# GNN attention layer: issue count of the edge-mask scatters across the projection phases, with a completeness assertion before the mask is read back

A Trainium2 kernel in Tile, reviewed for correctness before it was run.

## The reference

~~~python
import numpy as np
import jax
import jax.numpy as jnp
def _softmax(x, axis=-1):
    return jax.nn.softmax(x, axis=axis)
def _gelu(x):
    return jax.nn.gelu(x, approximate=True)
def _silu(x):
    return jax.nn.silu(x)
def _sigmoid(x):
    return jax.nn.sigmoid(x)
def _layernorm(x, axis=-1, eps=1e-05):
    m = jnp.mean(x, axis=axis, keepdims=True)
    v = jnp.var(x, axis=axis, keepdims=True)
    return (x - m) / jnp.sqrt(v + eps)
def _scatter_add(tgt, idx, src, axis=0):
    return tgt.at[idx].add(src)
def _segment_sum(src, seg, n):
    return jax.ops.segment_sum(src, seg, n)
kernel_name = 'mk_gnn_preln_d1_gnn_r8_733625'
def setup_inputs(seed: int=0):
    np.random.seed(seed)
    _w = jnp.asarray
    def _rec_inputs():
        import jax
        import jax.numpy as jnp
        _gk = jax.random.key(seed)
        x = -0.0005963 + 1.001 * jax.random.normal(jax.random.fold_in(_gk, 1), (384, 1024), jnp.float32)
        _s = jax.random.randint(jax.random.fold_in(_gk, 2), (3072,), 0, 384, jnp.int32)
        _d = jax.random.randint(jax.random.fold_in(_gk, 3), (3072,), 0, 384, jnp.int32)
        _loop = jnp.arange(384, dtype=jnp.int32)
        src = jnp.concatenate([_s, _d, _loop])
        dst = jnp.concatenate([_d, _s, _loop])
        _o = jnp.argsort(dst, stable=True)
        src = src[_o]
        dst = dst[_o]
        edge_type_5 = jax.random.randint(jax.random.fold_in(_gk, 12), (6528,), 0, 5, jnp.int32)
        return (x, src, dst, edge_type_5)
    x, src, dst, edge_type_5 = _rec_inputs()
    def _L0_gnn_setup():
        import jax, jax.numpy as jnp
        import numpy as np
        N = 384
        E = 12288
        IN_F = 1024
        OUT_F = 1024
        H = 16
        D = OUT_F // H
        NUM_ETYPES = 4
        def _build_mask(edge_index, edge_type, edge_type_weights, dtype):
            src, dst = (edge_index[0], edge_index[1])
            w = jax.nn.softplus(edge_type_weights)
            mask = jnp.full((N, N), -jnp.inf, dtype=dtype)
            mask = mask.at[src, dst].set(w[edge_type - 1])
            diag = jnp.diagonal(mask)
            idx = jnp.arange(N)
            mask = mask.at[idx, idx].set(jnp.where(jnp.isneginf(diag), w[3], diag))
            return mask
        key = jax.random.key(seed)
        ks = jax.random.split(key, 20)
        p = lambda k, shape: jax.random.normal(k, shape, dtype=jnp.float32) * 0.02
        return {'x': jax.random.normal(ks[0], (N, IN_F), dtype=jnp.float32), 'edge_index': jax.random.randint(ks[1], (2, E), 0, N), 'edge_type': jax.random.randint(ks[2], (E,), 1, NUM_ETYPES + 1), 'edge_type_weights': jnp.ones((NUM_ETYPES,), jnp.float32) + 0.1 * jax.random.normal(ks[3], (NUM_ETYPES,), dtype=jnp.float32), 'wq': p(ks[4], (OUT_F, IN_F)), 'bq': p(ks[5], (OUT_F,)), 'wk': p(ks[6], (OUT_F, IN_F)), 'bk': p(ks[7], (OUT_F,)), 'wv': p(ks[8], (OUT_F, IN_F)), 'bv': p(ks[9], (OUT_F,)), 'wiq': p(ks[10], (OUT_F, OUT_F)), 'biq': p(ks[11], (OUT_F,)), 'wik': p(ks[12], (OUT_F, OUT_F)), 'bik': p(ks[13], (OUT_F,)), 'wiv': p(ks[14], (OUT_F, OUT_F)), 'biv': p(ks[15], (OUT_F,)), 'wo': p(ks[16], (OUT_F, OUT_F)), 'bo': p(ks[17], (OUT_F,))}
    _L0_gnn_all = _L0_gnn_setup()
    _L0_gnn_in = {k: v for k, v in _L0_gnn_all.items() if k in ('edge_type_weights', 'wq', 'bq', 'wk', 'bk', 'wv', 'bv', 'wiq', 'biq', 'wik', 'bik', 'wiv', 'biv', 'wo', 'bo')}
    del _L0_gnn_all
    return {'x': x, 'src': src, 'dst': dst, 'edge_type_5': edge_type_5, 'L0_gnn_edge_type_weights': _L0_gnn_in['edge_type_weights'], 'L0_gnn_wq': _L0_gnn_in['wq'], 'L0_gnn_bq': _L0_gnn_in['bq'], 'L0_gnn_wk': _L0_gnn_in['wk'], 'L0_gnn_bk': _L0_gnn_in['bk'], 'L0_gnn_wv': _L0_gnn_in['wv'], 'L0_gnn_bv': _L0_gnn_in['bv'], 'L0_gnn_wiq': _L0_gnn_in['wiq'], 'L0_gnn_biq': _L0_gnn_in['biq'], 'L0_gnn_wik': _L0_gnn_in['wik'], 'L0_gnn_bik': _L0_gnn_in['bik'], 'L0_gnn_wiv': _L0_gnn_in['wiv'], 'L0_gnn_biv': _L0_gnn_in['biv'], 'L0_gnn_wo': _L0_gnn_in['wo'], 'L0_gnn_bo': _L0_gnn_in['bo']}
def reference(x, src, dst, edge_type_5, L0_gnn_edge_type_weights, L0_gnn_wq, L0_gnn_bq, L0_gnn_wk, L0_gnn_bk, L0_gnn_wv, L0_gnn_bv, L0_gnn_wiq, L0_gnn_biq, L0_gnn_wik, L0_gnn_bik, L0_gnn_wiv, L0_gnn_biv, L0_gnn_wo, L0_gnn_bo):
    import jax
    import jax.numpy as jnp
    def _L0_gnn_ref(x, edge_index, edge_type, edge_type_weights, wq, bq, wk, bk, wv, bv, wiq, biq, wik, bik, wiv, biv, wo, bo):
        import jax, jax.numpy as jnp
        import numpy as np
        N = 384
        E = 12288
        IN_F = 1024
        OUT_F = 1024
        H = 16
        D = OUT_F // H
        NUM_ETYPES = 4
        def _build_mask(edge_index, edge_type, edge_type_weights, dtype):
            src, dst = (edge_index[0], edge_index[1])
            w = jax.nn.softplus(edge_type_weights)
            mask = jnp.full((N, N), -jnp.inf, dtype=dtype)
            mask = mask.at[src, dst].set(w[edge_type - 1])
            diag = jnp.diagonal(mask)
            idx = jnp.arange(N)
            mask = mask.at[idx, idx].set(jnp.where(jnp.isneginf(diag), w[3], diag))
            return mask
        q = x @ wq.T + bq
        k = x @ wk.T + bk
        v = x @ wv.T + bv
        q2 = (q @ wiq.T + biq).reshape(N, H, D).transpose(1, 0, 2)
        k2 = (k @ wik.T + bik).reshape(N, H, D).transpose(1, 0, 2)
        v2 = (v @ wiv.T + biv).reshape(N, H, D).transpose(1, 0, 2)
        mask = _build_mask(edge_index, edge_type, edge_type_weights, x.dtype)
        scale = 1.0 / np.sqrt(D).astype(np.float32)
        scores = jnp.einsum('hnd,hmd->hnm', q2, k2) * scale + mask[None]
        attn = jax.nn.softmax(scores, axis=-1)
        out = jnp.einsum('hnm,hmd->hnd', attn, v2)
        out = out.transpose(1, 0, 2).reshape(N, OUT_F)
        return out @ wo.T + bo
    edge_index = jnp.stack([src, dst])
    h = jnp.maximum(_layernorm(x, axis=-1), 0.0)
    x = x + _L0_gnn_ref(h, edge_index, edge_type_5, L0_gnn_edge_type_weights, L0_gnn_wq, L0_gnn_bq, L0_gnn_wk, L0_gnn_bk, L0_gnn_wv, L0_gnn_bv, L0_gnn_wiq, L0_gnn_biq, L0_gnn_wik, L0_gnn_bik, L0_gnn_wiv, L0_gnn_biv, L0_gnn_wo, L0_gnn_bo)
    return x
_drawn_inputs = setup_inputs
def setup_inputs(seed=0):
    import zlib
    import numpy as np
    out = dict(_drawn_inputs(seed))
    spreads = {}
    factors = {'L0_gnn_edge_type_weights': 61.398,
     'L0_gnn_wq': 8.0,
     'L0_gnn_bq': 8.0,
     'L0_gnn_wk': 8.0,
     'L0_gnn_bk': 64.0,
     'L0_gnn_bv': 7.187,
     'L0_gnn_wiq': 8.0,
     'L0_gnn_biq': 35.58,
     'L0_gnn_wik': 8.0,
     'L0_gnn_bik': 64.0,
     'L0_gnn_biv': 4.526,
     'L0_gnn_bo': 2.887}
    for name, (base, spread) in spreads.items():
        noise = np.random.default_rng([zlib.crc32(name.encode()), seed]).standard_normal(out[name].shape)
        drawn = base * np.exp(spread * noise) if base else spread * noise
        out[name] = jnp.asarray(drawn.astype(out[name].dtype))
    for name, factor in factors.items():
        out[name] = (out[name] * factor).astype(out[name].dtype)
    return out
~~~

## The kernel before

This version gave wrong values:

~~~text
output 0 (384, 1024): relative error 7.471e-02 (under 2e-2 is asked for); farthest at (312, 659): 0.1966574341058731 for 0.866148829460144
~~~

~~~python
from contextlib import ExitStack
import concourse.bass as bass
import concourse.tile as tile
from concourse import mybir
from concourse.masks import make_identity
from concourse._compat import with_exitstack
F32 = mybir.dt.float32
F32R = mybir.dt.float32r
I32 = mybir.dt.int32
AF = mybir.ActivationFunctionType
OP = mybir.AluOpType
N, D, NT, KT, NP = 384, 1024, 3, 8, 8
E = 6528
EC = E // 128
CELLS = N * N
EPS = 1e-5
@with_exitstack
def gnn_kernel(ctx: ExitStack, tc: tile.TileContext, x, edges, erows, etw, wq, wk, wv, wiq, wik, wiv, wo,
               bcol, biv, bo, out):
    nc = tc.nc
    const = ctx.enter_context(tc.tile_pool(name="const", bufs=1))
    big = ctx.enter_context(tc.tile_pool(name="big", bufs=1))
    wpool = ctx.enter_context(tc.tile_pool(name="wpool", bufs=4))
    work = ctx.enter_context(tc.tile_pool(name="work", bufs=2))
    psum = ctx.enter_context(tc.tile_pool(name="psum", bufs=2, space=bass.MemoryType.PSUM))
    dram = ctx.enter_context(tc.tile_pool(name="dram", bufs=1, space=bass.MemoryType.DRAM))
    ctx.enter_context(tc.manual_schedule())
    def bank(tag):
        return psum.tile([128, 512], F32, tag=tag, name=tag)
    def gtile(tag):
        return big.tile([128, 2, KT, N], F32R, tag=tag, name=tag)
    chunks = [("v", m) for m in range(8)] + [("q", m) for m in range(8)]
    chunks += [("iv", k) for k in range(8)] + [("k", m) for m in range(8)]
    for p in range(8):
        chunks += [("iq", p), ("ik", p)]
    chunks += [("o", k) for k in range(8)]
    W = {"v": wv, "q": wq, "k": wk, "iq": wiq, "ik": wik, "iv": wiv, "o": wo}
    raw, whl = {}, {}
    NCH = len(chunks)
    SPLIT_ENG = {}
    def load(w):
        if w >= NCH:
            return
        n, m = chunks[w]
        raw[w] = wpool.tile([128, D], F32, tag="raw", name="raw", bufs=3)
        nc.sync.dma_start(raw[w], W[n][m])
    def split(w, lo_eng=None, dst=None):
        if w >= NCH:
            return
        if dst is None:
            t = wpool.tile([128, 2, D], F32R, tag="whl", name="whl", bufs=4)
            hi, lo = t[:, 0, :], t[:, 1, :]
        else:
            hi, lo = dst
        whl[w] = (hi, lo)
        nc.scalar.activation(hi, raw[w], AF.Copy)
        (lo_eng or nc.vector).tensor_tensor(lo, raw[w], hi.bitcast(F32), OP.subtract)
    G3 = gtile("g3")
    xall = G3.bitcast(F32).rearrange("p a k n -> p (a k n)")
    xt = [xall[:, t * D:(t + 1) * D] for t in range(NT)]
    xn = [xall[:, (NT + t) * D:(NT + t + 1) * D] for t in range(NT)]
    for t in range(NT):
        nc.sync.dma_start(xt[t], x[t * 128:(t + 1) * 128, :])
    load(0)
    ert = work.tile([128, N], F32, tag="e", name="er", bufs=6)
    er = ert[:EC, :256].bitcast(I32).rearrange("p (a j) -> p a j", a=2)
    nc.sync.dma_start(er, erows)
    ed = const.tile([128, 3 * EC], I32, name="ed")
    nc.sync.dma_start(ed, edges)
    load(1)
    bc = const.tile([128, 40], F32, name="bc")
    nc.sync.dma_start(bc, bcol)
    ew = const.tile([128, 4], F32, name="ew")
    nc.sync.dma_start(ew, etw.partition_broadcast(128))
    load(2)
    ident = const.tile([128, 128], F32, name="ident")
    make_identity(nc, ident)
    upper = const.tile([128, 128], F32, name="upper")
    nc.gpsimd.memset(upper, 1.0)
    nc.gpsimd.affine_select(upper, upper, pattern=[[1, 128]], compare_op=OP.is_gt, fill=0.0, base=0,
                            channel_multiplier=-1)
    epsc = const.tile([128, 1], F32, name="epsc")
    nc.vector.memset(epsc, EPS)
    sq = const.tile([128, 1], F32, name="sq")
    nc.scalar.activation(sq, epsc, AF.Sqrt)
    hT = gtile("g1")
    lnv = [work.tile([128, 8], F32, tag="mv", name="mv", bufs=3) for _ in range(NT)]
    def ln_stats(t):
        st = work.tile([128, 2, 6], F32, tag="bn", name="bn")
        for h in range(2):
            nc.vector.bn_stats(st[:, h, :], xt[t][:, h * 512:(h + 1) * 512])
        nc.vector.bn_aggr(lnv[t][:, 0:2], st)
    def ln_sqrt(t):
        nc.scalar.activation(lnv[t][:, 3:4], lnv[t][:, 1:2], AF.Sqrt, bias=epsc)
    def ln_scale(t):
        mv = lnv[t]
        ve, sd, y, a, b, nb = (mv[:, i:i + 1] for i in range(2, 8))
        nc.vector.tensor_scalar(ve, mv[:, 1:2], EPS, None, op0=OP.add)
        nc.vector.reciprocal(y, sd)
        nc.vector.scalar_tensor_tensor(a, y, y, ve, op0=OP.mult, op1=OP.mult)
        nc.vector.tensor_scalar(a, a, -0.5, 1.5, op0=OP.mult, op1=OP.add)
        nc.vector.tensor_tensor(b, y, a, OP.mult)
        nc.vector.scalar_tensor_tensor(nb, mv[:, 0:1], -1.0, b, op0=OP.mult, op1=OP.mult)
    def ln_norm(t):
        nc.scalar.activation(xn[t], xt[t], AF.Identity, bias=lnv[t][:, 7:8], scale=lnv[t][:, 6:7])
    def ln_transpose(t):
        pss = []
        for half in range(2):
            ps = bank("st"[half])
            for j in range(4):
                k = half * 4 + j
                nc.tensor.transpose(ps[:, j * 128:(j + 1) * 128], xn[t][:, k * 128:(k + 1) * 128], ident)
            pss.append(ps)
        return pss
    def ln_hi(t, half, ps):
        hi = hT[:, 0, half * 4:half * 4 + 4, t * 128:(t + 1) * 128]
        nc.scalar.activation(hi, ps.rearrange("p (k n) -> p k n", k=4), AF.Relu)
    def ln_lo(t, half, ps):
        hi = hT[:, 0, half * 4:half * 4 + 4, t * 128:(t + 1) * 128]
        lo = hT[:, 1, half * 4:half * 4 + 4, t * 128:(t + 1) * 128]
        nc.vector.scalar_tensor_tensor(lo, ps.rearrange("p (k n) -> p k n", k=4), 0.0, hi.bitcast(F32),
                                       op0=OP.max, op1=OP.subtract)
    for i in range(36):
        ps = bank("g")
        nc.tensor.transpose(ps[:, :128], ident, ident)
    ln_stats(0)
    ln_sqrt(0)
    ln_scale(0)
    ln_stats(1)
    ln_norm(0)
    ln_sqrt(1)
    ln_scale(1)
    ln_stats(2)
    ln_sqrt(2)
    ln_norm(1)
    ln_scale(2)
    p0 = ln_transpose(0)
    ln_hi(0, 0, p0[0])
    ln_norm(2)
    ln_hi(0, 1, p0[1])
    ln_lo(0, 0, p0[0])
    ln_lo(0, 1, p0[1])
    split(0, nc.gpsimd)
    p1 = ln_transpose(1)
    ln_hi(1, 0, p1[0])
    ln_hi(1, 1, p1[1])
    ln_lo(1, 0, p1[0])
    ln_lo(1, 1, p1[1])
    p2 = ln_transpose(2)
    ln_hi(2, 0, p2[0])
    ln_hi(2, 1, p2[1])
    ln_lo(2, 0, p2[0])
    ln_lo(2, 1, p2[1])
    split(1, nc.gpsimd)
    key = const.tile([128, EC], F32, name="key")
    cnt = const.tile([128, EC], F32, name="cnt")
    val = const.tile([128, EC], F32, name="val")
    idx = const.tile([128, EC], I32, name="idx")
    w8 = const.tile([128, 12], F32, name="w8")
    tmpe = ed.bitcast(F32).rearrange("p (a c) -> p a c", a=3)
    dump = const.tile([128, 1], F32, name="dump")
    tabs = [dram.tile([CELLS + 128, 1], F32, name=f"tab{g}") for g in range(2)]
    ma = const.tile([128, NT, N], F32, name="ma")
    krow = dram.tile([EC, 128], F32, name="krow")
    mbt = {}
    SPLITC = 26
    def mask_init():
        nc.vector.tensor_scalar(w8[:, 0:4], ew, 0.0, None, op0=OP.max)
        nc.vector.scalar_tensor_tensor(w8[:, 4:8], ew, -1.0, ew, op0=OP.mult, op1=OP.min)
        nc.scalar.activation(w8[:, 4:8], w8[:, 4:8], AF.Exp)
        nc.scalar.activation(w8[:, 4:8], w8[:, 4:8], AF.Ln, bias=1.0)
        nc.vector.tensor_tensor(w8[:, 4:8], w8[:, 4:8], w8[:, 0:4], OP.add)
        nc.vector.tensor_scalar(w8[:, 4:8], w8[:, 4:8], 8.0, None, op0=OP.mult)
        src, dst, ty = (tmpe[:, i, :] for i in range(3))
        nc.vector.tensor_copy(ed.bitcast(F32), ed)
        nc.vector.scalar_tensor_tensor(key, src, float(N), dst, op0=OP.mult, op1=OP.add)
        nc.vector.tensor_scalar(val, ty, 0.0, w8[:, 7:8], op0=OP.is_equal, op1=OP.mult)
        for i in range(4):
            nc.vector.tensor_scalar(src, ty, float(i + 1), w8[:, 4 + i:5 + i], op0=OP.is_equal, op1=OP.mult)
            nc.vector.tensor_tensor(val, val, src, OP.add)
        nc.gpsimd.iota(dump.bitcast(I32), pattern=[[0, 1]], base=CELLS, channel_multiplier=1)
        nc.vector.tensor_copy(w8[:, 8:9], dump.bitcast(I32))
    def key_rows():
        kr = work.tile([128, N], F32, tag="e", name="kr", bufs=6)
        kf = ert[:EC, :256].rearrange("p (a j) -> p a j", a=2)
        nc.vector.tensor_copy(kf, er)
        nc.vector.scalar_tensor_tensor(kr[:EC, :128], kf[:, 0, :], float(N), kf[:, 1, :], op0=OP.mult, op1=OP.add)
        nc.sync.dma_start(krow, kr[:EC, :128])
    rows = {}
    PA = 9
    sc_order = []
    for i in range(SPLITC):
        sc_order.append(i)
        if SPLITC + i < EC:
            sc_order.append(SPLITC + i)
    def parts(g):
        return [(c0 + g * PA, min(c0 + (g + 1) * PA, c1)) for c0, c1 in ((0, SPLITC), (SPLITC, EC))]
    def key_load(g):
        t = work.tile([128, 2, NT, N], F32R, tag="pt", name="rows")
        rv = t.bitcast(F32).rearrange("p a k n -> p (a k n)")
        for s, (c0, c1) in enumerate(parts(g)):
            dst = rv[:, s * PA * 128:(s * PA + c1 - c0) * 128]
            for c in range(c0, c1):
                rows[c] = rv[:, (s * PA + c - c0) * 128:(s * PA + c - c0 + 1) * 128]
            nc.sync.dma_start(dst, krow[c0:c1, :].rearrange("c j -> (c j)").partition_broadcast(128))
    def mask_tables():
        neg = work.tile([128, N], F32, tag="e", name="neg", bufs=6)
        nc.gpsimd.memset(neg, -1.0)
        nc.gpsimd.memset(ma, -3.0e38)
        for j in range(NT):
            blk = ma[:, j, j * 128:(j + 1) * 128]
            nc.vector.tensor_scalar(blk, ident, 3.0e38, -3.0e38, op0=OP.mult, op1=OP.add)
            nc.vector.scalar_tensor_tensor(blk, ident, w8[:, 7:8], blk, op0=OP.mult, op1=OP.add)
        for g, (m, col) in enumerate(((ma, ma[:, 0, 0:1]), (neg[:, None, :].to_broadcast([128, NT, N]), neg[:, 0:1]))):
            nc.sync.dma_start(tabs[g][:CELLS, :].rearrange("(j p m) o -> p j (m o)", p=128, m=N), m)
            nc.sync.dma_start(tabs[g][CELLS:, :], col)
    def mask_detect(c):
        junk = work.tile([128, 128], mybir.dt.bfloat16, tag="junk", name="junk", bufs=2)
        nc.vector.scalar_tensor_tensor(junk, rows[c], key[:, c:c + 1], upper,
                                       op0=OP.is_equal, op1=OP.mult, accum_out=cnt[:, c:c + 1])
    def mask_index(cs):
        t0 = tmpe[:, 0, cs]
        nc.vector.tensor_scalar(t0, key[:, cs], -1.0, w8[:, 8:9], op0=OP.mult, op1=OP.add)
        nc.vector.scalar_tensor_tensor(t0, cnt[:, cs], 0.5, t0, op0=OP.is_gt, op1=OP.mult)
        nc.vector.tensor_tensor(t0, t0, key[:, cs], OP.add)
        nc.vector.tensor_copy(idx[:, cs], t0)
    def mask_scatter(i):
        c = sc_order[i]
        nc.gpsimd.indirect_dma_start(out=tabs[0 if c < SPLITC else 1],
                                     out_offset=bass.IndirectOffsetOnAxis(ap=idx[:, c:c + 1], axis=0),
                                     in_=val[:, c:c + 1], in_offset=None)
    def mask_finish():
        mbs = work.tile([128, 2, NT, N], F32R, tag="pt", name="mbs")
        mbt["m"], mbt["s"] = mbs[:, 0, :, :].bitcast(F32), mbs[:, 1, :, :].bitcast(I32)
        for g, m in enumerate((ma, mbt["m"])):
            nc.sync.dma_start(m, tabs[g][:CELLS, :].rearrange("(j p m) o -> p j (m o)", p=128, m=N))
    def mask_select():
        nc.vector.tensor_scalar(mbt["s"], mbt["m"], 0.0, None, op0=OP.is_ge)
        nc.vector.copy_predicated(ma, mbt["s"], mbt["m"])
    def mm3(ps, lhi, llo, rhi, rlo, first, last):
        nc.tensor.matmul(ps, lhi, rhi, start=first, stop=False)
        nc.tensor.matmul(ps, lhi, rlo, start=False, stop=False)
        nc.tensor.matmul(ps, llo, rhi, start=False, stop=last)
    def colmm(ps, w, src, k):
        hi, lo = whl[w]
        mm3(ps[:, :N], hi[:, k * 128:(k + 1) * 128], lo[:, k * 128:(k + 1) * 128],
            src[:, 0, k, :], src[:, 1, k, :], k == 0, k == KT - 1)
    def evac(ps, hi, lo, bias):
        nc.scalar.activation(hi, ps[:, :N], AF.Identity, bias=bias)
        nc.vector.scalar_tensor_tensor(lo, ps[:, :N], bias, hi.bitcast(F32), op0=OP.add, op1=OP.subtract)
    w = 0
    pend = []
    def flush():
        while pend:
            pend.pop(0)()
    def slot_head(w):
        load(w + 3)
        flush()
        split(w + 2)
    def proj(src, dst, bidx, extra=None):
        nonlocal w
        for m in range(8):
            slot_head(w)
            ps = bank("g")
            for k in range(KT):
                colmm(ps, w, src, k)
            pend.append(lambda ps=ps, m=m: evac(ps, dst[:, 0, m, :], dst[:, 1, m, :],
                                                bc[:, bidx * 8 + m:bidx * 8 + m + 1]))
            if extra:
                extra(m)
            w += 1
    def extra_v(m):
        if m == 0:
            key_rows()
            key_load(0)
            key_load(1)
            mask_init()
        else:
            detect(m)
    def detect(s):
        if s == 1:
            mask_tables()
        for i in range(5 * (s - 1), min(EC, 5 * s)):
            mask_detect(sc_order[i])
            if i % (2 * PA) == 2 * PA - 1 or i == EC - 1:
                g = i // (2 * PA)
                for c0, c1 in parts(g):
                    mask_index(slice(c0, c1))
                if g == 0:
                    key_load(2)
        if s >= 4:
            scatters(3 if s < 8 else 2)
        if s == 11:
            biv_load()
    def extra_q(m):
        detect(8 + m)
    nsc = [0]
    def scatters(n):
        for _ in range(n):
            if nsc[0] < EC:
                mask_scatter(nsc[0])
                nsc[0] += 1
    bivs = {}
    def biv_load():
        t = work.tile([128, 2, 2, N], F32R, tag="ks", name="bivt")
        bivs["b"] = t.bitcast(F32).rearrange("p a k n -> p (a k n)")[:, 0:D]
        nc.sync.dma_start(bivs["b"], biv.partition_broadcast(128))
    vT = gtile("g2")
    proj(hT, vT, 2, extra_v)
    qT = gtile("g3")
    proj(hT, qT, 0, extra_q)
    vhl = big.tile([128, NT, NP, 4, 64], F32R, tag="g4", name="vhl")
    accs = [bank("stasta"[i]) for i in range(6)]
    for k in range(8):
        slot_head(w)
        hi, lo = whl[w]
        for t in range(NT):
            for h in range(2):
                mm3(accs[t * 2 + h], vT[:, 0, k, t * 128:(t + 1) * 128], vT[:, 1, k, t * 128:(t + 1) * 128],
                    hi[:, h * 512:(h + 1) * 512], lo[:, h * 512:(h + 1) * 512], k == 0, k == KT - 1)
        scatters(2)
        w += 1
    def v2_evac(i):
        t, h = divmod(i, 2)
        tv = work.tile([128, 4, 2, 64], F32, tag="tv", name="tv")
        nc.vector.tensor_tensor(tv.rearrange("p a b c -> p (a b c)"), accs[i], bivs["b"][:, h * 512:(h + 1) * 512], OP.add)
        hi = vhl[:, t, h * 4:h * 4 + 4, 0:4:3, :]
        nc.scalar.activation(hi, tv, AF.Copy)
        nc.vector.tensor_tensor(vhl[:, t, h * 4:h * 4 + 4, 1:3, :], tv, hi.bitcast(F32), OP.subtract)
    def extra_k(m):
        if 0 < m <= 6:
            pend.append(lambda: v2_evac(m - 1))
        if m == 2:
            mask_finish()
        if m == 6:
            pend.append(mask_select)
    kT = gtile("g2")
    proj(hT, kT, 1, extra_k)
    flush()
    ao = gtile("g1")
    stacks = {}
    gps = {}
    def qk_done(w):
        n, p = chunks[w]
        nat = work.tile([128, 2, N], F32R, tag="nat", name="nat", bufs=2)
        evac(gps[w], nat[:, 0, :], nat[:, 1, :], bc[:, (3 if n == "iq" else 4) * 8 + p:(3 if n == "iq" else 4) * 8 + p + 1])
        nf = nat.bitcast(F32)
        if n == "iq":
            qs = work.tile([128, 2, N], F32R, tag="qs", name="qs")
            qf = qs.bitcast(F32)
            nc.sync.dma_start(qf[0:64, 0, :], nf[0:64, 0, :])
            nc.sync.dma_start(qf[64:128, 0, :], nf[0:64, 1, :])
            nc.sync.dma_start(qf[0:64, 1, :], nf[64:128, 1, :])
            nc.sync.dma_start(qf[64:128, 1, :], nf[64:128, 0, :])
            stacks["q", p] = qs
        else:
            ks = work.tile([128, 2, 2, N], F32R, tag="ks", name="ks")
            kf = ks.bitcast(F32)
            for o in range(2):
                for r in range(2):
                    nc.sync.dma_start(kf[r * 64:(r + 1) * 64, o, :, :], nf[o * 64:(o + 1) * 64, :, :])
            stacks["k", p] = ks
    def fill_qk():
        nonlocal w
        lo_sel = 0
        for p in range(8):
            for n in ("iq", "ik"):
                load(w + 3)
                if pendq:
                    pendq.pop(0)()
                split_late(w + 2)
                gps[w] = bank("g")
                src = qT if n == "iq" else kT
                for k in range(KT):
                    colmm(gps[w], w, src, k)
                    yield 3
                pendq.append(lambda w=w: qk_done(w))
                w += 1
        pendq.pop(0)()
    pendq = []
    W0 = 32
    WO = NCH - 8
    def split_late(w2):
        if w2 >= NCH:
            return
        split(w2, nc.gpsimd if w2 % 2 else None)
    otile = {}
    oacc = {}
    def wo_prep(k):
        if k < 2:
            return
        if k == 4:
            otile[0] = gtile("g3").rearrange("p a k n -> p (a k n)")
        if k == 7:
            otile[1] = gtile("g2").rearrange("p a k n -> p (a k n)")
        dst = None
        if k >= 4:
            g, b = otile[0 if k < 7 else 1], (k - 4) * 2048 if k < 7 else 0
            dst = (g[:, b:b + 1024], g[:, b + 1024:b + 2048])
        split(WO + k, None, dst)
    def omm(t, h, k):
        hi, lo = whl[WO + k]
        mm3(oacc[t, h], ao[:, 0, k, t * 128:(t + 1) * 128], ao[:, 1, k, t * 128:(t + 1) * 128],
            hi[:, h * 512:(h + 1) * 512], lo[:, h * 512:(h + 1) * 512], k == 0, k == KT - 1)
    def fill_o():
        for h in range(2):
            oacc[0, h] = bank("g")
        for k in range(7):
            if k < 6:
                wo_prep(k + 2)
            if k + 3 < 8 and k >= 0:
                load_o(k + 3)
            for h in range(2):
                omm(0, h, k)
                yield 4
    def load_o(k):
        if WO + k not in raw:
            load(WO + k)
    st_ps, es, sts, tps, pts, avs, aof = {}, {}, {}, {}, {}, {}, {}
    S = 48
    def do_S(i):
        h, t = divmod(i, 3)
        p, o = divmod(h, 2)
        qs, ks = stacks["q", p], stacks["k", p]
        ps = st_ps[i] = bank("s")
        for s in range(2):
            nc.tensor.matmul(ps[:, :N], qs[:, o, t * 128:(t + 1) * 128], ks[:, o, s, :], start=(s == 0), stop=(s == 1))
    def do_ttr(i):
        t = i % 3
        e = es[i] = work.tile([128, N], F32, tag="e", name="e", bufs=6)
        s = sts[i] = work.tile([128, 4], F32, tag="s", name="s", bufs=8)
        nc.vector.tensor_tensor_reduce(e, st_ps.pop(i)[:, :N], ma[:, t, :], -0.125, 3.0e38, OP.add, OP.min, s[:, 0:1])
    def do_exp(i):
        s = sts[i]
        nc.scalar.activation(es[i], es[i], AF.Exp, bias=s[:, 0:1], scale=-1.0, accum_out=s[:, 1:2])
    def do_norm(i):
        s = sts[i]
        nc.vector.reciprocal(s[:, 2:3], s[:, 1:2])
        nc.gpsimd.tensor_tensor(es[i], es[i], s[:, 2:3].to_broadcast([128, N]), OP.mult)
    def do_T(i):
        ps = tps[i] = bank("t")
        for k in range(3):
            nc.tensor.transpose(ps[:, k * 128:(k + 1) * 128], es[i][:, k * 128:(k + 1) * 128], ident)
    def do_pt(i):
        h, t = divmod(i, 3)
        if t == 0:
            pts[h] = work.tile([128, 2, 3, N], F32R, tag="pt", name="pt")
        hi = pts[h][:, 0, :, t * 128:(t + 1) * 128]
        lo = pts[h][:, 1, :, t * 128:(t + 1) * 128]
        pv = tps.pop(i)[:, :N].rearrange("p (k n) -> p k n", k=3)
        nc.scalar.activation(hi, pv, AF.Copy)
        nc.vector.tensor_tensor(lo, pv, hi.bitcast(F32), OP.subtract)
    def do_A(h):
        p, o = divmod(h, 2)
        ps = avs[h] = bank("a")
        for k in range(3):
            for s in range(2):
                nc.tensor.matmul(ps[:, :N], vhl[:, k, p, 2 * o:2 * o + 2, :], pts[h][:, s, k, :],
                                 start=(k == 0 and s == 0), stop=(k == 2 and s == 1))
    def do_ao(h):
        p, o = divmod(h, 2)
        if o == 0:
            aof[p] = work.tile([128, N], F32, tag="aof", name="aof")
        tmp = work.tile([128, N], F32, tag="aot", name="aot", bufs=1)
        ps = avs.pop(h)
        m, l = slice(o * 64, o * 64 + 64), slice(64 - o * 64, 128 - o * 64)
        nc.scalar.activation(tmp[m, :], ps[l, :N], AF.Copy)
        nc.vector.tensor_tensor(aof[p][m, :], ps[m, :N], tmp[m, :], OP.add)
    def do_aos(h):
        p = h // 2
        nc.scalar.activation(ao[:, 0, p, :], aof[p], AF.Copy)
        nc.gpsimd.tensor_tensor(ao[:, 1, p, :], aof[p], ao[:, 0, p, :].bitcast(F32), OP.subtract)
    LT, LA = 5, 7
    fq = fill_qk()
    fo = fill_o()
    state = {"gen": fq}
    credit = [0.0]
    def fill(n):
        credit[0] += n
        while credit[0] > 0:
            try:
                credit[0] -= next(state["gen"])
            except StopIteration:
                credit[0] = 0.0
                return
    fill(72)
    per_step = 8
    acc = 0.0
    for i in range(S + LA + 4):
        if i < 41:
            fill(per_step // 2)
        elif i == 41:
            fill(999)
            state["gen"] = fo
            wo_prep(0)
        if i >= 42:
            fill(4)
        if i < S:
            do_S(i)
        if i < 41:
            fill(per_step - per_step // 2)
        if 0 <= i - LT < S:
            do_T(i - LT)
        j = i - LA
        if j >= 2 and (j - 2) % 3 == 0 and (j - 2) // 3 < 16:
            do_A((j - 2) // 3)
        if 0 <= i - LT - 1 < S:
            do_pt(i - LT - 1)
        if 0 <= i - 1 < S:
            do_ttr(i - 1)
        if 0 <= i - 2 < S:
            do_exp(i - 2)
        if 0 <= i - 3 < S:
            do_norm(i - 3)
        if j >= 3 and (j - 3) % 3 == 0 and (j - 3) // 3 < 16:
            do_ao((j - 3) // 3)
        if j >= 4 and (j - 4) % 6 == 3:
            do_aos((j - 4) // 3)
    fill(999)
    bot = work.tile([128, 2, 2, N], F32R, tag="ks", name="bot")
    bob = bot.bitcast(F32).rearrange("p a k n -> p (a k n)")[:, 0:D]
    nc.sync.dma_start(bob, bo.partition_broadcast(128))
    xb = []
    for t in range(NT):
        r = wpool.tile([128, D], F32, tag="raw", name="raw", bufs=3)
        nc.sync.dma_start(r, x[t * 128:(t + 1) * 128, :])
        nc.gpsimd.tensor_tensor(r, r, bob, OP.add)
        xb.append(r)
    def finish(t, h):
        y = work.tile([128, 512], F32, tag="tv", name="y")
        nc.vector.tensor_tensor(y, oacc[t, h], xb[t][:, h * 512:(h + 1) * 512], OP.add)
        nc.sync.dma_start(out[t * 128:(t + 1) * 128, h * 512:(h + 1) * 512], y)
    omm(0, 0, 7)
    omm(0, 1, 7)
    finish(0, 0)
    finish(0, 1)
    for i, (t, h) in enumerate(((1, 0), (1, 1), (2, 0), (2, 1))):
        oacc[t, h] = bank("stst"[i])
        for k in range(8):
            omm(t, h, k)
        finish(t, h)
def kernel(x, src, dst, edge_type_5, L0_gnn_edge_type_weights, L0_gnn_wq, L0_gnn_bq, L0_gnn_wk, L0_gnn_bk,
           L0_gnn_wv, L0_gnn_bv, L0_gnn_wiq, L0_gnn_biq, L0_gnn_wik, L0_gnn_bik, L0_gnn_wiv, L0_gnn_biv,
           L0_gnn_wo, L0_gnn_bo):
    import numpy as np
    import concourse.bacc as bacc
    from concourse.bass_utils import run_bass_kernel_spmd
    def rows(w):
        return np.ascontiguousarray(np.asarray(w).reshape(8, 128, 8, 128).transpose(0, 3, 2, 1)).reshape(8, 128, 1024)
    def cols(w):
        return np.ascontiguousarray(np.asarray(w).T).reshape(8, 128, 1024)
    ins = {
        "x": np.asarray(x),
        "edges": np.ascontiguousarray(np.concatenate(
            [np.asarray(a).reshape(EC, 128).T for a in (src, dst, edge_type_5)], axis=1)),
        "erows": np.ascontiguousarray(np.stack([np.asarray(a).reshape(EC, 128) for a in (src, dst)], axis=1)),
        "etw": np.asarray(L0_gnn_edge_type_weights),
        "wq": rows(L0_gnn_wq), "wk": rows(L0_gnn_wk), "wv": rows(L0_gnn_wv),
        "wiq": rows(L0_gnn_wiq), "wik": rows(L0_gnn_wik),
        "wiv": cols(L0_gnn_wiv), "wo": cols(L0_gnn_wo),
        "bcol": np.ascontiguousarray(np.concatenate(
            [np.asarray(b).reshape(8, 128).T for b in (L0_gnn_bq, L0_gnn_bk, L0_gnn_bv, L0_gnn_biq, L0_gnn_bik)],
            axis=1)),
        "biv": np.asarray(L0_gnn_biv), "bo": np.asarray(L0_gnn_bo),
    }
    nc = bacc.Bacc("TRN2", target_bir_lowering=False, num_devices=1)
    arrays, args = {}, []
    for name, a in ins.items():
        arrays[f"in_{name}_dram"] = a
        args.append(nc.dram_tensor(f"in_{name}_dram", a.shape, mybir.dt.from_np(a.dtype), kind="ExternalInput").ap())
    args.append(nc.dram_tensor("out_0_dram", (N, D), F32, kind="ExternalOutput").ap())
    with tile.TileContext(nc) as tc:
        gnn_kernel(tc, *args)
    r = run_bass_kernel_spmd(nc, [arrays], core_ids=[0])
    return r.results[0]["out_0_dram"]
~~~

## The change

The attention mask is built in DRAM by 51 indirect scatters of 128 edges each, issued a few at a time between the projection matmuls so that GpSimd works while TensorE is busy. The change issues three scatters per step instead of two in the `iv` phase, so that every edge column is in a table before `mask_finish` reads the tables back. An assertion in `mask_finish` ties the issue schedule to the number of edge columns.

~~~diff
--- before.py
+++ after.py
@@ -229,8 +229,9 @@
         nc.gpsimd.indirect_dma_start(out=tabs[0 if c < SPLITC else 1],
                                      out_offset=bass.IndirectOffsetOnAxis(ap=idx[:, c:c + 1], axis=0),
                                      in_=val[:, c:c + 1], in_offset=None)
     def mask_finish():
+        assert nsc[0] == EC
         mbs = work.tile([128, 2, NT, N], F32R, tag="pt", name="mbs")
         mbt["m"], mbt["s"] = mbs[:, 0, :, :].bitcast(F32), mbs[:, 1, :, :].bitcast(I32)
         for g, m in enumerate((ma, mbt["m"])):
             nc.sync.dma_start(m, tabs[g][:CELLS, :].rearrange("(j p m) o -> p j (m o)", p=128, m=N))
@@ -317,9 +318,9 @@
         for t in range(NT):
             for h in range(2):
                 mm3(accs[t * 2 + h], vT[:, 0, k, t * 128:(t + 1) * 128], vT[:, 1, k, t * 128:(t + 1) * 128],
                     hi[:, h * 512:(h + 1) * 512], lo[:, h * 512:(h + 1) * 512], k == 0, k == KT - 1)
-        scatters(2)
+        scatters(3)
         w += 1
     def v2_evac(i):
         t, h = divmod(i, 2)
         tv = work.tile([128, 4, 2, 64], F32, tag="tv", name="tv")
~~~

## The check

The check is the build for the chip, then a run in the instruction-level simulator with its race detector on. The run must end, and the outputs must be finite and agree with the reference within bounds. The ways it can end:

A. it passes
B. a data race: two accesses to the same memory (SBUF, PSUM or DRAM) that nothing orders, a PSUM bank conflict among them
C. a semaphore race: a wait that different increments can meet, or an increment or clear that is not ordered with a wait and can change what the wait sees
D. deadlock or hang: instructions wait on each other for ever, whether the build finds the cycle, the simulator stops, or the run times out
E. NaN or inf turns up in an output or on the way
F. wrong values: finite, but they differ from the reference by more than the check allows
G. a read of memory that was never written or still holds another tile's data, or an access out of bounds
H. the build refuses the kernel: no space, an operand or instruction that the hardware rules do not allow, or a check of the builder such as low-precision accumulation
I. the chip stops the program with an error

## The review, before the run

**Scatter count, the point of the change.** `EC = 6528 // 128 = 51`. `detect(s)` calls `scatters(3 if s < 8 else 2)` for `s >= 4`.
- `extra_v` reaches s = 4..7, which gives 12 scatters.
- `extra_q` reaches s = 8..15, which gives 16 more, 28 in all.
- The `iv` loop has 8 trips. At two each the total was 44, so seven columns never reached a table. At three each it is 52, and `if nsc[0] < EC` caps it at 51.

`mask_finish` runs in `extra_k(2)`, after that loop, so `assert nsc[0] == EC` holds. `nsc` is assigned later in the same function but before the call, so the closure resolves.

**Does the shortfall explain the old error?** Positions 44..50 of `sc_order` are columns 22, 48, 23, 49, 24, 50 and 25, about 14 % of the edges. The scores have a spread in the hundreds, so softmax is nearly one-hot and about 14 % of (head, row) choices go wrong.

The row-varying variance of `v2` is about 0.057. The output error variance is about 0.14·2·0.057·0.41 ≈ 0.0065, a deviation of about 0.08 against outputs of size about 1. The reported 7.47e-2 fits, which leaves little sign of a second fault, though it cannot exclude a small one.

**Index ready before scatter.** `mask_index` runs at i = 17, 35 and 50, that is at s = 4, 8 and 11. `parts(g)` gives columns 0–8/26–34, 9–17/35–43 and 18–25/44–50. These are exactly positions 0–17, 18–35 and 36–50.
- Position 0 is issued at s = 4, after `mask_index` for group 0.
- Position 18 is issued at s = 11, after group 1 at s = 8.
- Positions 28–50 are issued in the `iv` loop, after all groups.

**Order of scatters.** All writes to one `tabs[g]` are tracked writes to one DRAM tile, so they chain in program order and the later column wins. `mask_finish` reads both tables after the last writers, positions 50 (column 25) and 49 (column 50). The seven new scatters have the same form as the 44 that already ran without a reported race.

**Duplicate destinations.** The Trainium skill's "DMA: Bandwidth & Descriptors" page requires unique indices within one scatter. `upper` keeps j > p, so `cnt` counts later equal keys. `mask_index` then redirects such an edge to `CELLS + p`, distinct per partition and inside `CELLS + 128`. Keys stay below 147456, exact in fp32. A duplicate across the two tables goes to table 1 through `copy_predicated`, which holds the later columns.

**Slots.** The extra scatters allocate no tile; `idx` and `val` are in `const`. Tag `pt` has two slots:
- `rows(2)` follows the last read of group 0.
- `mbs` takes the slot of `rows(1)`, last read at i = 35.
- The first `pts` tiles come after `mask_select`.

No slot order changed.

**Hang.** The `sync` DMAs in `mask_finish` wait for GpSimd scatters that precede them in program order. Those wait on Vector work that is earlier still. Three scatters per step lengthen the GpSimd queue and may hold back weight loads queued on `sync`, but they add no backward wait.

**Mask values.** Type 0 maps to `w8[:, 7:8]`, matching `w[-1]`; types 1..4 map to columns 4..7. The factor 8 cancels the −0.125 scale. Edge weights near 61 keep every value above the −1 marker, so `is_ge` 0 is safe.

**NaN or inf.** Masked scores are −3e38, scaled to 3.75e37, and exp gives 0. The diagonal is always finite, so no row sum is zero.

**Attention layout.** `qs` stacks hi and lo against duplicated `ks`. `vhl` positions 0 and 3 are hi, 1 and 2 lo, and `do_ao` adds the two halves. All of this is unchanged.

**PSUM.** Banks and accumulation groups are untouched: four tags with two buffers each, eight banks.

**Least trust:** the numerics behind the old error, since a near one-hot softmax amplifies small score errors. The hi/lo products keep score error far below typical gaps.

A 0.91, B 0.02, C 0.01, D 0.015, E 0.005, F 0.03, G 0.005, H 0.004, I 0.001

Forecast: A

## The result

The version passed the check.

## Why

**The count decides it.** `EC` is 51.
- `detect(s)` calls `scatters(3 if s < 8 else 2)` from s = 4. That issues 4 × 3 = 12 scatters for s = 4..7 and 8 × 2 = 16 for s = 8..15, 28 in all.
- The `iv` loop has eight trips. At two each the total was 44; at three it would be 52, and `if nsc[0] < EC:` stops at 51.

The seven left out before were positions 44..50 of `sc_order`, columns 22, 48, 23, 49, 24, 50 and 25. Unless an issued edge had the same key, their cells kept the tables' initial values, so 896 edges had no effect on the mask.

The two versions differ only in `scatters(3)` and the assertion, which emits no instruction. The run without the seven columns gave 7.471e-02; the version with them passes. That pins the old error to the missing scatters.

**Read-back comes last.** `mask_finish` is called from `extra_k` at m = 2, after the `iv` loop. `assert nsc[0] == EC` now stops the build if the schedule falls short. With seven `iv` trips the total would be 49; before the assertion such a slip gave finite wrong values. The margin is one scatter.

**No scatter runs ahead of its index.** `mask_index` covers positions 0–17 at s = 4, 18–35 at s = 8 and 36–50 at s = 11. Position 0 goes out at s = 4 after its index, position 18 at s = 11, and position 28 onward in the `iv` loop. Raising the 3 in `detect` to 5 would issue 20 scatters by s = 7, and positions 18 and 19 would read `idx` columns not yet written (not run).

**The last duplicate wins.** `sc_order` lists each table's columns in rising order. Inside a column, `upper` makes `cnt` count later equal keys, and `mask_index` moves such an edge to row `CELLS + p`, which the read-back of `[:CELLS, :]` skips. Across the tables, `nc.vector.copy_predicated(ma, mbt["s"], mbt["m"])` prefers the one with later columns. A flipped `upper` would keep the earlier edge's type where a key repeats inside a column (not run).

**Reused memory.** The added scatters allocate nothing; `idx` and `val` are in `const`. `mbs` takes a `pt` slot whose `rows` tile was last read at detect position 35 or 50, both before the `iv` loop, and that order is unchanged. The table reads wait for scatters earlier in the code, whose inputs come from still earlier Vector work, so no wait points backward.

**Not settled.** The error of the passing version is not shown, so its distance from 2e-2 is unknown. No run removes the duplicate handling or the two-table split, so nothing above shows how much this input depends on either. What the extra scatters cost in time is not shown.

## On a chip

The Trainium skill's "DMA: Bandwidth & Descriptors" page says that repeated indices in one scatter keep only one writer's data, and that only a completion semaphore orders one DMA's writes before a dependent DMA. The code avoids repeats by redirection to `CELLS + p`, but the waits between scatters and read-back are generated, not written in the kernel, and nothing shown tests them on a chip. How closely a chip matches the simulator's rounding of the hi/lo `F32R` splits and of `Exp` also rests on nothing shown.

## The review in hindsight

The forecast was right. The step that decided it was the full count, 12 + 16 + 24 capped at 51 against `EC = 51`, followed by the name of each column that the old schedule dropped. The review then asked whether those seven columns were enough to explain 7.47e-2, rather than trusting that the change matched the fault, and it set the steps of `mask_index` against the steps at which positions 0, 18 and 28–50 are issued.

Its variance estimate gives the score spread and the `v2` variance without working; both follow from the 0.02 weight scale and the `factors` of the reference, but no run prints them. It was offered as a plausibility check and left room for a second fault, which is the weight it could bear. The statement that scatters to one table "chain in program order" was given without a line to show it; the clean run of the race detector supports that they are ordered.

## What to carry to other kernels

When work is issued a few items at a time across several phases, add up every phase's calls and compare the total with the number of items before the consumer is emitted. A guard such as `if nsc[0] < EC:` hides a surplus but never reports a shortfall, so an assertion at the consumer is worth its line. When the rate goes up, check also that no item is issued before its inputs are computed. When a change is meant to cure a wrong value, estimate whether the missing work can account for the size of the old error.
